# A change to a kernel

A Trainium2 kernel in raw Bass. Each change is traced through the code before it is run; then its result is given, and at the end why.

## The inputs

From the reference program:

~~~python
kernel_name = 'mk_gnn_preln_d2_gnn_r8_50a306'
~~~

The reference program's inputs, by name, type and shape:

~~~text
x: float32 [6250, 128]
src: int32 [106250]
dst: int32 [106250]
edge_attr_128: float32 [106250, 128]
L0_gnn_lin_w: float32 [3, 128, 128]
L0_gnn_lin_b: float32 [3, 128]
L0_gnn_linl_w: float32 [3, 128, 128]
L0_gnn_linl_b: float32 [3, 128]
L0_gnn_linr_w: float32 [3, 128, 128]
L0_gnn_ln_g: float32 [2, 128]
L0_gnn_ln_b: float32 [2, 128]
L1_gnn_msg_w1: float32 [384, 128]
L1_gnn_msg_b1: float32 [128]
L1_gnn_msg_w2: float32 [128, 128]
L1_gnn_msg_b2: float32 [128]
L1_gnn_upd_w1: float32 [256, 128]
L1_gnn_upd_b1: float32 [128]
L1_gnn_upd_w2: float32 [128, 128]
L1_gnn_upd_b2: float32 [128]
~~~

## The kernel

This version passes the check below. Parts that the changes do not touch are left out, as marked.

~~~python
from contextlib import ExitStack
import numpy as np
import concourse.bass as bass
from concourse import mybir
N, D, E = 6250, 128, 106250
P = 128
NT = -(-N // P)
NPAD = NT * P
K = 8
GE = P * K
RING = 4
NG = RING * (-(-E // (GE * RING)))
# ... lines 13 to 16 left out
BW = TB * P
assert NB * TB == NT
EPS = 1e-5
TW = 8
BN = 256
NC = EPAD // P
NCOL = NC + 8
PAIRS = NPAD // (2 * TW)
# ... lines 25 to 30 stand in the diff
F32, BF16, I32, F16 = mybir.dt.float32, mybir.dt.bfloat16, mybir.dt.int32, mybir.dt.float16
ALU, ACT, AX = mybir.AluOpType, mybir.ActivationFunctionType, mybir.AxisListType
C_IOTA, C_BASE, C_NODE, C_ID, C_END = 0, P, P + NT, P + 2 * NT, 2 * P + 2 * NT
MATS = ["lin0", "lin1", "lin2", "wl0", "wl1", "wl2", "wr0", "wr1", "wr2",
        "m_src", "m_dst", "m_edge", "m_w2", "u_x", "u_agg", "u_w2"]
ROWS = ["lin_b0", "lin_b1", "lin_b2", "wl_b0", "wl_b1", "wl_b2", "m_b1", "m_b2", "u_b2"]
# ... lines 37 to 39 left out
def gnn_kernel(nc, x, src, dst, src_c, dst_c, dst_t, dst_g, dst_r, edge_attr, consts, codes, bases,
               mats, rows, cols, out):
    ctx = ExitStack()
    with ctx:
        def sb(name, shape, dt=F32):
            return ctx.enter_context(nc.sbuf_tensor(name, shape, dt))
        def sem(name):
            return ctx.enter_context(nc.semaphore(name))
# ... lines 48 to 54 stand in the diff
        con = sb("con", [P, C_END])
        iota = sb("iota", [P, CODES], F16)
        mat = sb("mat", [P, len(MATS), D])
        col = sb("col", [P, len(COLS)])
        row_parts = sb("row_parts", [P, len(ROWS), D], BF16)
        row_sum = sb("row_sum", [P, P], BF16)
        ub2 = sb("ub2", [P, D])
        ones = sb("ones", [P, P], BF16)
# ... lines 63 to 66 left out
        ends_i = sb("ends_i", [NG, 3, K], I32)
        ends_f = sb("ends_f", [NG, 3, K])
        win_m = sb("win_m", [NG, 2], I32)
        win_s = sb("win_s", [NG, 2], I32)
        win = sb("win", [1, NG, 4], I32)
# ... lines 72 to 85 stand in the diff
        ea = [buf[:, i * GE:(i + 1) * GE] for i in range(2)]
        eat = buf[:, 2 * GE:3 * GE]
# ... lines 88 to 90 left out
        urelu_b = small[:, 0:4, :].rearrange("p t f -> p (t f)")[:, 0:BW]
        flat = rows_g[:, :, :, :].rearrange("p r k f -> p (r k f)")
# ... lines 93 to 108 stand in the diff
        rstd = sb("rstd", [P, 2])
        tmp = tab[1][:, :, :].rearrange("p a n -> p (a n)").bitcast(F32)
# ... lines 111 to 128 left out
        first_f = slot[0][0:1, 0:PAIRS]
        end_f = [slot[0][0:1, i * PAIRS:(i + 1) * PAIRS] for i in (1, 2)]
        steps = own_h[:, 0:14 * 2 * PAIRS].rearrange("p (j t) -> p j t", j=14)
        def pb(name):
# ... lines 133 to 144 stand in the diff
        in_con, in_row, in_mat = sem("in_con"), sem("in_row"), sem("in_mat")
        in_ends, in_edges = sem("in_ends"), sem("in_edges")
        in_x = [sem(f"in_x{b}") for b in range(NB)]
        row_split, rows_split = sem("row_split"), sem("rows_split")
        ready, chain = sem("ready"), sem("chain")
        ends_made, ends_out, ends_in = sem("ends_made"), sem("ends_out"), sem("ends_in")
        scanned, turned_ends, ends_kept = sem("scanned"), sem("turned_ends"), sem("ends_kept")
        stepped, counted, spans = sem("stepped"), sem("counted"), sem("spans")
        b_stats, b_std, b_rstd, b_norm = sem("b_stats"), sem("b_std"), sem("b_rstd"), sem("b_norm")
# ... lines 154 to 162 stand in the diff
        averaged, projected, measured, rooted = (sem(n) for n in ("averaged", "projected", "measured", "rooted"))
        normed, flipped, feat_made, lin_made = (sem(n) for n in ("normed", "flipped", "feat_made", "lin_made"))
# ... lines 165 to 171 stand in the diff
        in_dst, cnt_in, cleared = sem("in_dst"), sem("cnt_in"), sem("cleared")
        x1_in, final_out = sem("x1_in"), sem("final_out")
        idx_in = [sem(f"idx_in{s}") for s in range(RING)]
        gathered = [sem(f"gathered{s}") for s in range(RING)]
        passed = sem("passed")
        e_hot, e_summed, e_added = sem("e_hot"), sem("e_summed"), sem("e_added")
        ea_in = [sem("ea_in0"), sem("ea_in1")]
        dt_in = [sem("dt_in0"), sem("dt_in1")]
        turned, eat_made, hot_t, q_added = sem("turned"), sem("eat_made"), sem("hot_t"), sem("q_added")
        m_done, m_sum, m_relu, msg_used = sem("m_done"), sem("m_sum"), sem("m_relu"), sem("msg_used")
        u_mean, u_proj, u_bias, u_agg, u_prod, u_sum, u_relu, u_out, u_sb = (
            sem("u_" + n) for n in ("mean", "proj", "bias", "agg", "prod", "sum", "relu", "out", "sb"))
        M = {k: mat[:, i, :] for i, k in enumerate(MATS)}
        R = {k: row_parts[:, i, :] for i, k in enumerate(ROWS)}
        C = {k: col[:, i:i + 1] for i, k in enumerate(COLS)}
        ident = con[:, C_ID:C_ID + P]
        def tile(t, i):
            return t[:, bass.ds(i * P, P)]
# ... lines 190 to 197 left out
        def dsts(t, u, w):
            return t[:, bass.ds(u * BN, w)]
        class Step:
# ... lines 201 to 208 left out
            def then(self):
                return Step(self.g + 1, self.like + 1, False)
            def ended(self, lead):
                return self.g + (lead + 1)
            def turn(self):
                return (self.g - (self.par - 2)) * 8
        LEAD = 2
        LAST = Step(3 * NBK - 1, 3 * NBK - 1)
        def run_steps(eng, do):
# ... lines 218 to 224 stand in the diff
                    do(Step(g, g))
        class Windows:
# ... lines 227 to 234 left out
            def load(self, j):
                for i, r in enumerate(self.old):
                    self.eng.reg_mov(r, self.now[4 * (RING - 3 + i // 3) + i % 3])
                self.eng.load(self.now, win[0:1, bass.ds(j * RING, RING), :].rearrange("o g c -> o (g c)"))
            def regs(self, s):
                return self.now[4 * s:4 * s + 3] if s >= 0 else self.old[3 * (s + 3):3 * (s + 3) + 3]
            def of(self, s):
# ... lines 242 to 250 left out
        class Pairs:
            def __init__(self, eng, name):
                self.eng = eng
                self.r = [eng.alloc_register(f"{name}_span{i}") for i in range(8)]
                self.ext = eng.alloc_register(f"{name}_ext")
                self.over = eng.alloc_register(f"{name}_over")
                eng.reg_mov(self.ext, 0)
            def load(self, pair):
                self.eng.load(self.r, span[0:1, bass.ds(pair, 4), :].rearrange("o t c -> o (t c)"))
            def load_one(self, pair):
                self.eng.load(self.r[0:2], span[0:1, bass.ds(pair, 1), :].rearrange("o t c -> o (t c)"))
            def first(self, i):
                return self.eng.snap(self.r[2 * i], min_val=0, max_val=NC)
            def end(self, i):
                return self.eng.snap(self.r[2 * i + 1], min_val=2, max_val=NC + 2)
            def count(self):
                return self.eng.snap(self.ext, min_val=0, max_val=1 << 20)
            def used(self):
                self.eng.reg_add(self.ext, self.ext, 1)
            def load_over(self):
                self.eng.load([self.over], over[0:1, 0:1])
            def is_over(self):
                return self.eng.snap(self.over, min_val=0, max_val=1)
# ... lines 274 to 291 left out
        def _(sp):
# ... lines 293 to 299 left out
            sp.dma_start(base, bases).then_inc(in_con, 16)
            sp.dma_start(row[:, :, :], rows.partition_broadcast(P)).then_inc(in_row, 16)
# ... lines 302 to 312 left out
            def load_adj(s):
                n = s.then()
                sp.wait_ge(summed_up, s.g)
                if s.like == NBK - 1:
# ... lines 317 to 343 stand in the diff
                if NBK - 1 <= s.like < 3 * NBK - 1:
                    load_adj(s)
# ... lines 346 to 354 stand in the diff
                else:
                    sp.wait_ge(kept, s.u + 1)
                    sp.dma_start(node_rows(x1_dram, s.u, s.w), tiles(keep[:, 0:s.w])).then_inc(x1_out, 16)
                    sp.wait_ge(staged, s.u + 1)
                    sp.dma_start(node_rows(table, s.u, s.w), tiles(stage[:, 0:s.w])).then_inc(tab_out, 16)
            run_steps(sp, steps_of)
            store(LAST)
            sp.wait_ge(summed_up, 3 * NBK)
            sp.wait_ge(averaged, LAST.ended(LEAD))
            def group_loads(j, s, again):
                g = j * RING + s
                if again:
                    sp.wait_ge(gathered[s], j * 16 * K)
                    sp.sem_inc(passed, 1)
                sp.dma_start(idx[:, s, :], src[:, bass.ds(g * K, K)]).then_inc(idx_in[s], 16)
                sp.wait_ge(turned, g + 1)
                sp.sem_inc(passed, 1)
# ... lines 372 to 375 left out
                sp.sem_inc(passed, 1)
                sp.dma_start(dtb[s % 2], dst_t[bass.ds(g, 1), :].partition_broadcast(P)).then_inc(dt_in[s % 2], 16)
# ... lines 378 to 384 left out
        def _(pool):
            pool.sem_inc(m_relu, RING)
            pool.wait_ge(ends_made, 1)
            pool.dma_start(ends_dram.rearrange("r (g k) -> g r k", k=K), ends_f[:, :, :]).then_inc(ends_out, 16)
            pool.wait_ge(ends_out, 16)
            pool.dma_start(ends[:, :, 0:NC], ends_dram.rearrange("(o r) c -> o r c", o=1)).then_inc(ends_in, 16)
# ... lines 391 to 404 stand in the diff
            pool.wait_ge(tab_out, 16 * (NBK + 1))
            with pool.Fori(0, SUPER) as j:
                for s in range(RING):
                    pool.wait_ge(m_relu, j * RING + s + 1)
                    pool.wait_ge(idx_in[s], (j + 1) * 16)
                    pool.sem_inc(passed, 1)
# ... lines 411 to 416 left out
        def _(pe):
            w = Windows(pe, "pe")
            pairs = Pairs(pe, "pe")
# ... lines 420 to 430 left out
            def mm(at, lhs, rhs, start, stop):
                return nc.tensor.matmul(at, lhs, rhs, start=start, stop=stop, skip_group_check=True)
# ... lines 433 to 439 left out
            def lin_block(b):
# ... lines 441 to 445 left out
                acc = (ps_h, ps_x)[b % 2]
# ... lines 447 to 482 left out
            pe.wait_ge(spans, 2)
            pairs.load_over()
            def make_pair(pair, i):
# ... lines 486 to 492 stand in the diff
                    if pair == 0:
                        pe.wait_ge(b_split, NB)
                    if pair >= 2:
                        pe.wait_ge(evac, pair - 1)
                else:
                    pe.wait_ge(evac, pair - 1)
# ... lines 499 to 501 left out
                with pe.If(pairs.first(r) + 2 < pairs.end(r)):
                    with pe.Fori(pairs.first(r) + 2, pairs.end(r)):
                        pe.wait_ge(ext_hot, pairs.count() + 1)
                        mm(at[0], ext_lo[:, 0, :], ext_mov[:, 0, :], False, True)
                        mm(at[1], ext_lo[:, 1, :], ext_mov[:, 1, :], False, True).then_inc(ext_used, 1)
                        pairs.used()
                mm(at[1], lo[:, r, 3 * P:4 * P], mov[:, r, 2, :], False, True).then_inc(built, 1)
            def sum_tile(s, t):
# ... lines 510 to 519 stand in the diff
                        pe.wait_ge(up_kept, s.prev.u + 2)
                        pe.sem_inc(passed, 1)
                    with pe.Fori(0, s.w // (2 * TW)) as p:
                        pairs.load_one(s.u * PB + p)
                        for j in range(2):
                            def visit_col():
                                pe.wait_ge(ext_hot, pairs.count() + 1)
                            visit_col()
                            mm(ps_left, ext_lo[:, 0, :], ext_mov[:, 0, :], True, False).then_inc(ext_used, 1)
                            pairs.used()
                            with pe.Fori(pairs.first(0) + (j + 1), pairs.end(0) + j):
                                visit_col()
                                mm(ps_left, ext_lo[:, 0, :], ext_mov[:, 0, :], False, True).then_inc(ext_used, 1)
                                pairs.used()
                            n = pe.snap(leftover, min_val=0, max_val=1 << 20)
                            mm(ps_left[0:1, 0:1], zeros[0:1, 0:1], zeros[0:1, 0:1], False, True) \
# ... lines 536 to 559 stand in the diff
                if s.layer == 2:
                    pe.wait_ge(up_kept, s.u + 1)
                for h in range(s.w // P):
                    last = nc.tensor.transpose(ps_turn[:, h * P:(h + 1) * P], y[:, h * P:(h + 1) * P], ident)
                last.then_inc(flipped, 1)
            def feed(s):
                l = s.layer
# ... lines 567 to 579 left out
            def steps_of(s):
                if s.layer == 0:
                    pe.wait_ge(evac, (s.g + 1) * PB if s.w == BN else PAIRS)
                else:
                    pe.wait_ge(adj_in[s.par], (s.g - (NBK - 1 - s.par)) * 8)
                pe.wait_ge(averaged, s.g + LEAD - 1)
                if s.like == 0:
                    pe.wait_ge(b_split, NB)
                after = {3: project, 7: flip, 10: feed} if s.pairs == PB else {1: project, 3: flip, 5: feed}
                if s.makes:
                    per = -(-(NT - 1) // s.pairs)
                    for i in range(s.pairs):
                        make_pair((s.g + 1) * PB + i, i)
                        for t in range(i * per, min((i + 1) * per, NT - 1)):
                            sum_tile(s, t)
                        if s.prev and i in after:
# ... lines 596 to 606 stand in the diff
                sum_tile(s, NT - 1).then_inc(summed_up, 1)
            for i in range(PB):
                make_pair(i, i)
            run_steps(pe, steps_of)
            project(LAST)
            flip(LAST)
            feed(LAST)
# ... lines 614 to 622 left out
            def sum_visits(window, rows_of, rows_sem, rows_value):
                pe.wait_ge(rows_sem, rows_value)
                pe.sem_inc(passed, 1)
# ... lines 626 to 646 left out
            def edge_products(m, s):
                acc = ps_m[s % 2]
# ... lines 649 to 653 left out
            def node_products(s):
                acc = ps_m[s % 2]
# ... lines 656 to 716 left out
        def _(act):
# ... lines 718 to 734 left out
            for b in range(NB):
# ... lines 736 to 738 left out
                if b == 1:
                    act.wait_ge(turned_ends, 1)
                    nc.scalar.activation(edge_cols, ps_b[:, 0:14], ACT.Copy).then_inc(ends_kept, 1)
# ... lines 742 to 745 left out
            act.wait_ge(xt_out, 16 * NB)
            def keep_pair(pair, i, par, again):
# ... lines 748 to 757 stand in the diff
                    .then_inc(rooted, 1)
            def features(s):
                act.wait_ge(flipped, s.g + 1)
                if s.layer < 2:
                    act.wait_ge(feat_out, (s.g + 1) * 16)
                    nc.scalar.activation(feat[:, 0:s.w], ps_turn[:, 0:s.w], ACT.Identity,
                                         bias=C[f"b{s.layer}"], scale=C[f"g{s.layer}"]).then_inc(feat_made, 1)
                else:
                    nc.scalar.activation(feat[:, 0:s.w], ps_turn[:, 0:s.w], ACT.Relu).then_inc(feat_made, 1)
            def first_part(s):
                act.wait_ge(lin_made, s.g + 1)
                part = dsts(tab[(s.layer + 1) % 2][:, 0, :], s.u, s.w)
                if s.layer < 2:
                    nc.scalar.activation(part, ps_lin[:, 0:s.w], ACT.Relu).then_inc(part_made, 1)
                else:
                    act.wait_ge(tab_out, (s.u + 1) * 16)
                    nc.scalar.activation(stage[:, 0:s.w], ps_lin[:, 0:s.w], ACT.Copy).then_inc(staged, 1)
# ... lines 775 to 782 stand in the diff
                        keep_pair((s.g + 1) * PB + i, i, 1 - s.par, again)
# ... lines 784 to 797 stand in the diff
            def eat_group(m):
                act.wait_ge(turned, m + 3)
                act.wait_ge(m_done, m + 2)
                nc.scalar.activation(eat, ps_t[:, :], ACT.Copy).then_inc(eat_made, 1)
# ... lines 802 to 806 left out
            def update_load(b):
                act.wait_ge(u_agg, b + 1)
                act.sem_inc(passed, 1)
                act.dma_start(tiles(blk(cnt, b)), dram_blk(x1_dram, b)).then_inc(x1_in, 16)
# ... lines 811 to 852 left out
        def _(dve):
            w = Windows(dve, "dve")
            pairs = Pairs(dve, "dve")
# ... lines 856 to 862 left out
            prev = dve.alloc_register("dve_prev")
            leftover = dve.alloc_register("dve_left")
            for r in (visit, qvisit, prev, leftover):
                dve.reg_mov(r, 0)
            dve.sem_inc(e_added, 2)
# ... lines 868 to 875 stand in the diff
            for i in range(3):
                dve.memset(row_sum[32 * i:32 * i + 1, :], 1.0)
            dve.memset(ends, MANY)
# ... lines 879 to 884 stand in the diff
            dve.wait_ge(in_ends, 32)
            by_chunk = [t.rearrange("g (k e) -> g k e", e=P) for t in (dst_g_sb, dst_r_sb)]
# ... lines 887 to 914 left out
            def split_block(b):
                acc = (ps_h, ps_x)[b % 2][:, 0:BW]
                part = [blk(tab[0][:, i, :], b) for i in range(3)]
# ... lines 918 to 920 left out
                dve.tensor_tensor(part[2], rest_b, part[1], ALU.subtract).then_inc(b_split, 1)
            def edge_codes():
                dve.wait_ge(in_edges, 32)
                at, of = two_i, slice(1, NC + 1)
# ... lines 925 to 930 stand in the diff
                link(dve.tensor_scalar(at, src_i, P - 1, None, ALU.bitwise_and))
                link(dve.tensor_tensor(line[:, of], line[:, of], at, ALU.add))
# ... lines 933 to 989 left out
            dve.wait_ge(spans, 2)
# ... lines 991 to 995 left out
            def make_hot(pair, i):
                if i % 4 == 0:
                    pairs.load(pair)
                r = i % 4
# ... lines 1000 to 1010 stand in the diff
                with dve.If(first + 2 < pairs.end(r)):
                    with dve.Fori(first + 2, pairs.end(r)) as c:
                        make_further(c, pair * 2, 2)
            def make_further(c, t, n):
# ... lines 1015 to 1021 stand in the diff
                dve.wait_ge(ext_rel, e + 1)
                for k in range(n):
                    last = make_lo(ext_lo[:, k, :], 0, k, 4)
                last.then_inc(ext_hot, 1)
                pairs.used()
            def make_left(s):
                with dve.If(0 < pairs.is_over()):
                    with dve.Fori(0, s.w // (2 * TW)) as p:
                        pairs.load_one(s.u * PB + p)
                        for j in range(2):
                            with dve.Fori(pairs.first(0) + j, pairs.end(0) + j) as c:
# ... lines 1033 to 1044 stand in the diff
                    at[0] += 1
# ... lines 1046 to 1072 stand in the diff
                dve.sem_inc(passed, 1)
                for h in range(n):
                    last = dve.bn_aggr(mv[:, h, :], st6[:, h, :])
                last.then_inc(measured, 1)
                if s.layer == 2:
                    dve.wait_ge(x1_out, (s.u + 1) * 16)
                    for h in range(n):
                        c = slice(h * P, (h + 1) * P)
# ... lines 1081 to 1087 stand in the diff
                then(dve.reciprocal(rstd[:, 0:n], std[:, 0:n]))
                for h in range(n):
                    c = slice(h * P, (h + 1) * P)
                    last = dve.tensor_scalar(y[:, c], z[:, c], mv[:, h, 0:1], rstd[:, h:h + 1],
# ... lines 1092 to 1098 stand in the diff
                    then(dve.scalar_tensor_tensor(rest[:, 0:s.w], ps_lin[:, 0:s.w], 0.0, part[0],
                                                  ALU.max, ALU.subtract))
                else:
                    then(dve.tensor_tensor(rest[:, 0:s.w], ps_proj[:, 0:s.w], part[0], ALU.subtract))
                then(dve.tensor_scalar(part[1], rest[:, 0:s.w], 1.0, None, ALU.mult))
                dve.tensor_tensor(part[2], rest[:, 0:s.w], part[1], ALU.subtract).then_inc(split, 1)
            def group_windows():
# ... lines 1106 to 1108 left out
                dve.tensor_scalar(win_s[:, 1:2], win_s[:, 1:2], 1.0, None, ALU.add).then_inc(win_made, 1)
                dve.wait_ge(in_dst, 16)
                link(dve.tensor_copy(dst_f[:, :], dst_f[:, :].bitcast(I32)))
            def window_ends():
# ... lines 1113 to 1115 left out
                while step < NG:
                    link(dve.tensor_tensor(least[:, 1 - at, 0:P], least[:, at, 0:P], least[:, at, step:step + P],
                                           ALU.min))
# ... lines 1119 to 1133 stand in the diff
                    split_parts(s.prev)
                if s.like == NBK:
                    group_windows()
                if s.like == 2 * NBK:
                    window_ends()
                make_left(s)
# ... lines 1140 to 1146 stand in the diff
            dve.wait_ge(cleared, 1)
            dve.wait_ge(cnt_in, 16)
            dve.wait_ge(win_done, 1)
            dve.wait_ge(split, LAST.ended(LEAD))
            def add_last(v):
# ... lines 1152 to 1155 left out
                dve.tensor_tensor(a, a, ps_a[:, bass.ds((v + 1) % 2, 1), 0:P], ALU.add).then_inc(e_added, 1)
# ... lines 1157 to 1229 left out
def kernel(x, src, dst, edge_attr_128, L0_gnn_lin_w, L0_gnn_lin_b, L0_gnn_linl_w, L0_gnn_linl_b, L0_gnn_linr_w,
# ... lines 1231 to 1241 left out
    srcs, dsts = flat_src.reshape(NG, P, K), flat_dst.reshape(NG, P, K)
# ... lines 1243 to 1249 left out
    lin, wl, wr = (np.asarray(a).transpose(0, 2, 1) for a in (L0_gnn_lin_w, L0_gnn_linl_w, L0_gnn_linr_w))
# ... lines 1251 to 1280 left out
~~~

## The check

Each version is built for the chip and then run in the instruction-level simulator with its race detector on. The run must end, and the outputs must be finite and agree with the reference within bounds. A version can fail by a data race, a semaphore race, a deadlock, NaN or inf, wrong values, a read of memory that it has not written, or a refusal by the build. The simulator fills memory that was never written with NaN and refuses most reads of bytes that still belong to an earlier tile.

## Change 1, to the kernel above

~~~diff
--- before.py
+++ after.py
@@ -25,6 +25,7 @@
 PB = BN // (2 * TW)
 NBK = -(-NPAD // BN)
 CODES = NT * TW
+WIDE = CODES + TW
 TCOL = 896
 FULL = E // P
 MANY = 1e6
@@ -48,7 +49,7 @@
         table = nc.dram_tensor("table", (NPAD, D), F32).ap()
         x1_dram = nc.dram_tensor("x1_dram", (NPAD, D), F32).ap()
         xt_dram = nc.dram_tensor("xt_dram", (P, NPAD), F32).ap()
-        rc_dram = nc.dram_tensor("rc_dram", (1, NPAD), F32).ap()
+        rc_dram = nc.dram_tensor("rc_dram", (NT, P), F32).ap()
         win_dram = nc.dram_tensor("win_dram", (NG, 2), I32).ap()
         ends_dram = nc.dram_tensor("ends_dram", (3, NC), F32).ap()
         adj_dram = nc.dram_tensor("adj_dram", (NBK, P, NT, BN), BF16).ap()
@@ -72,14 +73,14 @@
         least = sb("least", [1, 2, 2 * P])
         over_f = sb("over_f", [1, 2])
         over = sb("over", [1, 1], I32)
-        ring = sb("ring", [P, 2, NT, BN], BF16)
+        ring = sb("ring", [P, 2, NT + 1, BN], BF16)
         tab = [sb("tab0", [P, 3, NPAD], BF16), sb("tab1", [P, 3, NPAD], BF16)]
         own = sb("own", [P, NPAD])
         rows_g = sb("rows_g", [P, RING, K, D])
         idx = sb("idx", [P, RING, K], I32)
         onehot = sb("onehot", [P, 2, K, P])
         small = sb("small", [P, 13, BN])
-        slot = [ring[:, i, :, :].rearrange("p s n -> p (s n)").bitcast(F32) for i in range(2)]
+        slot = [ring[:, i, 0:NT, :].rearrange("p s n -> p (s n)").bitcast(F32) for i in range(2)]
         agg, cnt = slot
         q_parts = tab[1]
         buf = tab[0][:, :, :].rearrange("p a n -> p (a n)").bitcast(F32)
@@ -93,16 +94,21 @@
         code, line = flat[:, 0:NCOL], flat[:, NCOL:2 * NCOL]
         base = flat[:, 2 * NCOL:2 * NCOL + 2 * PAIRS]
         span = flat[0:1, 2 * NCOL + 2 * PAIRS:2 * NCOL + 4 * PAIRS].bitcast(I32).rearrange("o (t c) -> o t c", c=2)
+        place = flat[:, 2 * NCOL + 4 * PAIRS:3 * NCOL + 4 * PAIRS]
         own_h = own[:, :].bitcast(BF16)
         lo = own_h[:, 0:4 * 512].rearrange("p (s c) -> p s c", s=4)
-        mov = own_h[:, 4 * 512:4 * 512 + 12 * CODES].rearrange("p (s k c) -> p s k c", s=4, k=3)
+        mov = own_h[:, 4 * 512:4 * 512 + 12 * WIDE].rearrange("p (s k c) -> p s k c", s=4, k=3)
         rel = sb("rel", [P, 5, 4])
         ext = onehot[:, :, :, :].rearrange("p s k n -> p (s k n)").bitcast(BF16)
         ext_lo = ext[:, 0:256].rearrange("p (s c) -> p s c", s=2)
-        ext_mov = ext[:, 256:256 + 2 * CODES].rearrange("p (s c) -> p s c", s=2)
-        left = ext[:, 256 + 2 * CODES:256 + 3 * CODES]
-        mean, z, y, feat, rest, keep, stage, *two = (small[:, i, :] for i in range(13))
-        res, xin, rc = two[0:2], two[2:4], two[4:6]
+        ext_mov = ext[:, 256:256 + 2 * WIDE].rearrange("p (s c) -> p s c", s=2)
+        left = ext[:, 256 + 2 * WIDE:256 + 3 * WIDE]
+        left_all = ext[:, 256 + 3 * WIDE:256 + 3 * WIDE + BN]
+        z, y, feat, rest, keep, stage, root, *two = (small[:, i, :] for i in range(11))
+        res, xin = two[0:2], two[2:4]
+        total = small[:, 11:13, :].rearrange("p a n -> p (a n)")[:, 0:BN + 2]
+        rc = sb("rc", [P, NT + 1])
+        degree = sb("degree", [P, 2])
         st6 = sb("st6", [P, 2, 6])
         mv = sb("mv", [P, 2, 2])
         std = sb("std", [P, 2])
@@ -133,12 +139,13 @@
             return ctx.enter_context(nc.psum_tensor(name, [P, GE], F32))
         ps_h, ps_t, ps_x, ps_b = pb("ps_h"), pb("ps_t"), pb("ps_x"), pb("ps_b")
         HB = GE // 2
-        sums = [ps_h[:, 0:BN], ps_h[:, HB:HB + BN]]
-        counts = [ps_h[:, BN:2 * BN], ps_h[:, HB + BN:HB + 2 * BN]]
+        sums = [ps_h[:, i * HB:i * HB + BN] for i in range(2)]
+        degrees = [ps_h[:, i * HB + BN:i * HB + BN + 2] for i in range(2)]
+        totals = [ps_h[:, i * HB:i * HB + BN + 2] for i in range(2)]
         ps_pair = [ps_x, ps_b]
         ps_proj, ps_lin = ps_t[:, 0:BN], ps_t[:, BN:2 * BN]
         ps_turn, ps_up = ps_t[:, HB:HB + BN], ps_t[:, HB + BN:HB + 2 * BN]
-        ps_left = ps_t[:, HB:HB + CODES]
+        ps_left = ps_t[:, HB:HB + WIDE]
         ps_m = [ps_x, ps_b]
         ps_u = {1: ps_x, 2: ps_b, 3: ps_x}
         ps_a = ps_h[:, :].rearrange("p (s c) -> p s c", s=2)
@@ -154,9 +161,9 @@
         b_turn, b_feat, b_lin, b_part, b_split = (sem(n) for n in ("b_turn", "b_feat", "b_lin", "b_part", "b_split"))
         xt_out = sem("xt_out")
         hot, built, evac = sem("hot"), sem("built"), sem("evac")
-        rel_made = sem("rel_made")
+        pooled = sem("pooled")
         ext_hot, ext_used, ext_rel = sem("ext_hot"), sem("ext_used"), sem("ext_rel")
-        left_sum, left_made = sem("left_sum"), sem("left_made")
+        left_sum, left_less, left_made = sem("left_sum"), sem("left_less"), sem("left_made")
         adj_out = [sem("adj_out0"), sem("adj_out1")]
         adj_in = [sem("adj_in0"), sem("adj_in1")]
         summed_up = sem("summed_up")
@@ -165,7 +172,8 @@
         part_made, split, kept, staged, up_kept = (sem(n) for n in ("part_made", "split", "kept", "staged", "up_kept"))
         within = [sem(f"within{i}") for i in range(3)]
         xin_in = [sem("xin_in0"), sem("xin_in1")]
-        rc_in, rc_out = [sem("rc_in0"), sem("rc_in1")], [sem("rc_out0"), sem("rc_out1")]
+        root_made, root_kept = sem("root_made"), sem("root_kept")
+        rc_made, rc_turned, rc_kept, rc_out = sem("rc_made"), sem("rc_turned"), sem("rc_kept"), sem("rc_out")
         res_in = [sem("res_in0"), sem("res_in1")]
         feat_out, tab_out, x1_out = sem("feat_out"), sem("tab_out"), sem("x1_out")
         win_made, win_out, win_in, win_done = sem("win_made"), sem("win_out"), sem("win_in"), sem("win_done")
@@ -218,7 +226,7 @@
             for l in range(3):
                 a, b = l * NBK + 1, (l + 1) * NBK - 2
                 do(Step(a - 1, a - 1))
-                with eng.Fori(0, (b - a) // 2) as i:
+                with nc.Fori(0, (b - a) // 2, engines=[eng.engine], hint_back_edge=True) as i:
                     for d in range(2):
                         do(Step(i * 2 + (a + d), a + 2 + d))
                 for g in (b, b + 1):
@@ -317,27 +325,18 @@
                     sp.wait_ge(adj_out[1], 16 * (NBK // 2))
                 if s.like == NBK:
                     sp.wait_ge(adj_out[0], 16 * (NBK // 2 + 1))
-                sp.dma_start(ring[:, n.par, :, 0:n.w],
+                sp.dma_start(ring[:, n.par, 0:NT, 0:n.w],
                              adj_dram[bass.ds(n.u, 1), :, :, 0:n.w].rearrange("b p s n -> (b p) s n")) \
                     .then_inc(adj_in[n.par], 16)
             def steps_of(s):
                 if s.layer == 0:
                     sp.wait_ge(evac, (s.g + 1) * PB if s.w == BN else PAIRS)
                     sp.dma_start(adj_dram[bass.ds(s.u, 1), :, :, 0:s.w].rearrange("b p s n -> (b p) s n"),
-                                 ring[:, s.par, :, 0:s.w]).then_inc(adj_out[s.par], 16)
+                                 ring[:, s.par, 0:NT, 0:s.w]).then_inc(adj_out[s.par], 16)
                 sp.wait_ge(projected, s.g + LEAD - 1)
                 if s.layer > 0:
                     sp.wait_ge(feat_out, (s.g - NBK + 2) * 16)
                 sp.dma_start(xin[s.par][:, 0:s.w], dsts(xt_dram, s.u, s.w)).then_inc(xin_in[s.par], 16)
-                if s.layer > 0:
-                    if s.first and s.layer == 1:
-                        sp.wait_ge(rc_out[0], 16 * (NBK // 2 + 1))
-                        sp.wait_ge(rc_out[1], 16 * (NBK // 2 + 1))
-                    if s.like == 2 * NBK - 1:
-                        sp.wait_ge(rc_out[0], 16 * (NBK // 2 + 2))
-                    sp.wait_ge(averaged, s.g + LEAD - 1)
-                    sp.dma_start(rc[s.par][:, 0:s.w], dsts(rc_dram, s.u, s.w).partition_broadcast(P)
-                                 .rearrange("p o n -> p (o n)")).then_inc(rc_in[s.par], 16)
                 if s.layer == 2:
                     sp.wait_ge(measured, s.g + LEAD - 1)
                     sp.dma_start(tiles(res[s.par][:, 0:s.w]), node_rows(x, s.u, s.w)).then_inc(res_in[s.par], 16)
@@ -346,9 +345,6 @@
                 if s.prev:
                     store(s.prev)
             def store(s):
-                if s.layer == 0:
-                    sp.wait_ge(averaged, s.ended(LEAD))
-                    sp.dma_start(dsts(rc_dram, s.u, s.w), rc[s.par][0:1, 0:s.w]).then_inc(rc_out[s.par], 16)
                 if s.layer < 2:
                     sp.wait_ge(feat_made, s.g + 1)
                     sp.dma_start(dsts(xt_dram, s.u, s.w), feat[:, 0:s.w]).then_inc(feat_out, 16)
@@ -391,14 +387,35 @@
             pool.wait_ge(in_row, 16)
             split_rows(pool, slice(1, len(ROWS)), rows_split)
             pool.dma_start(dst_f[:, :].bitcast(I32), dst).then_inc(in_dst, 16)
+            pairs = Pairs(pool, "pool")
+            pool.wait_ge(in_con, 48)
+            pool.wait_ge(spans, 2)
+            def place_pair(pair, i):
+                if i % 4 == 0:
+                    pairs.load(pair)
+                r = i % 4
+                if not isinstance(pair, int) or pair >= 4:
+                    pool.wait_ge(built, pair - 3)
+                first = pairs.first(r)
+                pool.tensor_tensor(rel[:, r, 0:3], line[:, bass.ds(first, 3)],
+                                   base[:, bass.ds(pair * 2, 1)].broadcast_to([P, 3]), ALU.subtract) \
+                    .then_inc(pooled, 1)
+            def place_block(pair, n):
+                for i in range(n):
+                    place_pair(pair + i, i)
+            place_block(0, PB)
+            with nc.Fori(1, NBK - 1, engines=[pool.engine]) as b:
+                place_block(b * PB, PB)
+            place_block((NBK - 1) * PB, PAIRS - (NBK - 1) * PB)
+            pool.wait_ge(rc_kept, 1)
+            pool.dma_start(rc_dram, stage[0:NT, 0:P]).then_inc(rc_out, 16)
             pool.wait_ge(win_made, 1)
             pool.dma_start(win_dram, win_s[:, :]).then_inc(win_out, 16)
             pool.wait_ge(win_out, 16)
             pool.dma_start(win[:, :, 0:2], win_dram.rearrange("(o g) c -> o g c", o=1)).then_inc(win_in, 16)
             pool.wait_ge(summed_up, 3 * NBK - 1)
-            pool.wait_ge(rc_out[0], 16 * (NBK // 2 + 2))
-            pool.wait_ge(rc_out[1], 16 * (NBK // 2 + 1))
-            pool.dma_start(cnt, rc_dram.partition_broadcast(P).rearrange("p o n -> p (o n)")).then_inc(cnt_in, 16)
+            pool.wait_ge(rc_out, 16)
+            pool.dma_start(cnt, rc_dram.rearrange("t p -> (t p)").partition_broadcast(P)).then_inc(cnt_in, 16)
             pool.wait_ge(summed_up, 3 * NBK)
             pool.memset(agg, 0.0).then_inc(cleared, 1)
             pool.wait_ge(averaged, LAST.ended(LEAD))
@@ -486,7 +503,7 @@
                 if i % 4 == 0:
                     pairs.load(pair)
                 acc = ps_pair[i % 2]
-                at = [acc[:, 0:CODES], acc[:, HB:HB + CODES]]
+                at = [acc[:, 0:WIDE], acc[:, HB:HB + WIDE]]
                 r = i % 4
                 pe.wait_ge(hot, pair + 1)
                 if isinstance(pair, int):
@@ -510,10 +527,11 @@
                 rhs = ring[:, s.par, t, 0:s.w]
                 for part in range(3):
                     last = mm(sums[s.par][:, 0:s.w], tab[s.layer % 2][:, part, t * P:(t + 1) * P], rhs,
-                              t == 0 and part == 0, t == NT - 1 and part == 2 and s.layer > 0)
-                if s.layer == 0:
-                    last = mm(counts[s.par][:, 0:s.w], ones[:, :], rhs, False, t == NT - 1)
+                              t == 0 and part == 0, t == NT - 1 and part == 2)
                 return last
+            def sum_degrees(s, of):
+                for h in range(s.w // P):
+                    mm(degrees[s.par][:, h:h + 1], of[:, h * P:(h + 1) * P], ones[:, 0:1], False, False)
             def sum_left(s):
                 with pe.If(0 < pairs.is_over()):
                     if s.layer == 2 and s.prev.layer == 2:
@@ -536,24 +554,25 @@
                                 .then_inc(left_sum, 1)
                             pe.wait_ge(left_made, n + 1)
                             at = p * (2 * TW) + j * TW
-                            for t in range(NT):
-                                rhs = left[:, t * TW:(t + 1) * TW]
+                            with pe.Fori(0, NT) as t:
                                 for part in range(3):
-                                    mm(sums[s.par][:, bass.ds(at, TW)],
-                                       tab[s.layer % 2][:, part, t * P:(t + 1) * P], rhs, False, False)
-                                if s.layer == 0:
-                                    mm(counts[s.par][:, bass.ds(at, TW)], ones[:, :], rhs, False, False)
+                                    mm(sums[s.par][:, bass.ds(at, TW)], tile(tab[s.layer % 2][:, part, :], t),
+                                       left[:, bass.ds(t * TW, TW)], False, False)
                             pe.reg_add(leftover, leftover, 1)
+                    if s.layer == 0:
+                        sum_degrees(s, left_all)
             def project(s):
                 l = s.layer
-                pe.wait_ge(averaged, s.ended(LEAD))
+                halves_of = [slice(h * P, (h + 1) * P) for h in range(s.w // P)]
                 pe.wait_ge(xin_in[s.par], s.turn())
                 pe.wait_ge(split, s.g + LEAD)
-                for h in range(s.w // P):
-                    at, c = ps_proj[:, h * P:(h + 1) * P], slice(h * P, (h + 1) * P)
-                    mm(at, mean[:, c], M[f"wl{l}"], True, False)
-                    mm(at, xin[s.par][:, c], M[f"wr{l}"], False, False)
-                    last = mm(at, row_sum[:, :], R[f"wl_b{l}"], False, True)
+                for c in halves_of:
+                    mm(ps_lin[:, c], xin[s.par][:, c], M[f"wr{l}"], True, False)
+                    last = mm(ps_lin[:, c], row_sum[:, :], R[f"wl_b{l}"], False, True)
+                last.then_inc(root_made, 1)
+                pe.wait_ge(averaged, s.ended(LEAD))
+                for c in halves_of:
+                    last = mm(ps_proj[:, c], total[:, c], M[f"wl{l}"], True, True)
                 last.then_inc(projected, 1)
             def flip(s):
                 pe.wait_ge(normed, s.g + 1)
@@ -596,11 +615,16 @@
                             after[i](s.prev)
                 else:
                     for t in range(NT - 1):
+                        if s.like == NBK and t == 40:
+                            pe.wait_ge(rc_made, NBK + 1)
+                            nc.tensor.transpose(ps_left[0:NT, 0:P], rc[:, 0:NT], ident).then_inc(rc_turned, 1)
                         if s.first and t == NT - 3:
                             pe.wait_ge(split, s.g + LEAD - 1)
                         sum_tile(s, t)
                         if t in (8, 24, 36):
                             {8: project, 24: flip, 36: feed}[t](s.prev)
+                if s.layer == 0:
+                    sum_degrees(s, ring[:, s.par, NT, :])
                 sum_left(s)
                 if s.first:
                     pe.wait_ge(split, s.g + LEAD)
@@ -748,10 +772,21 @@
                 if i == 0 and again is not None:
                     act.wait_ge(adj_out[par], again)
                 act.wait_ge(built, pair + 1)
-                got = ps_pair[i % 2][:, :].rearrange("p (k c) -> p k c", k=2)[:, :, 0:CODES]
+                got = ps_pair[i % 2][:, :].rearrange("p (k c) -> p k c", k=2)[:, :, 0:WIDE]
                 nc.scalar.activation(
                     ring[:, par, :, i * 2 * TW:(i + 1) * 2 * TW].rearrange("p s (k t) -> p s k t", k=2),
                     got.rearrange("p k (s t) -> p s k t", t=TW), ACT.Copy).then_inc(evac, 1)
+            def collect(s):
+                n = BN + s.w // P if s.layer == 0 else s.w
+                act.wait_ge(summed_up, s.g + 1)
+                act.wait_ge(projected, s.g + LEAD)
+                if s.layer == 0:
+                    act.wait_ge(rc_made, s.g + 1)
+                nc.scalar.activation(total[:, 0:n], totals[s.par][:, 0:n], ACT.Copy).then_inc(averaged, 1)
+            def keep_root(s):
+                act.wait_ge(root_made, s.g + 1)
+                act.wait_ge(measured, s.g + LEAD)
+                nc.scalar.activation(root[:, 0:s.w], ps_lin[:, 0:s.w], ACT.Copy).then_inc(root_kept, 1)
             def spread(s):
                 act.wait_ge(measured, s.ended(LEAD))
                 nc.scalar.activation(std[:, 0:s.w // P], mv[:, 0:s.w // P, 1], ACT.Sqrt, bias=eps[:, 0:1]) \
@@ -775,8 +810,8 @@
                     nc.scalar.activation(part, ps_proj[:, 0:s.w], ACT.Copy).then_inc(part_made, 1)
                     nc.scalar.activation(dsts(own, s.u, s.w), ps_up[:, 0:s.w], ACT.Copy).then_inc(up_kept, 1)
             def steps_of(s):
-                after = {5: spread, 8: features, 11: first_part} if s.pairs == PB else \
-                    {2: spread, 4: features, 5: first_part}
+                after = {2: collect, 3: keep_root, 5: spread, 8: features, 11: first_part} if s.pairs == PB else \
+                    {0: collect, 1: keep_root, 2: spread, 4: features, 5: first_part}
                 if s.makes:
                     for i in range(s.pairs):
                         again = (s.g + 1 - (1 - s.par)) * 8 if s.like else None
@@ -784,14 +819,22 @@
                         if s.prev and i in after:
                             after[i](s.prev)
                 elif s.prev:
+                    collect(s.prev)
+                    keep_root(s.prev)
                     spread(s.prev)
                     features(s.prev)
                     first_part(s.prev)
+                if s.like == NBK:
+                    act.wait_ge(rc_turned, 1)
+                    nc.scalar.activation(stage[0:NT, 0:P], ps_left[0:NT, 0:P], ACT.Copy).then_inc(rc_kept, 1)
                 if s.like == 2 * NBK:
+                    act.wait_ge(rc_out, 16)
                     act.wait_ge(feat_out, (2 * NBK + 1) * 16)
             for i in range(PB):
                 keep_pair(i, i, 0, None)
             run_steps(act, steps_of)
+            collect(LAST)
+            keep_root(LAST)
             spread(LAST)
             features(LAST)
             first_part(LAST)
@@ -868,8 +911,8 @@
             dve.sem_inc(m_sum, 2)
             for s in (averaged, measured, split):
                 dve.sem_inc(s, LEAD)
-            for s in (*rc_out, x1_out):
-                dve.sem_inc(s, 16)
+            dve.sem_inc(x1_out, 16)
+            dve.sem_inc(rc_made, 1)
             dve.memset(zeros[:, :], 0.0)
             dve.memset(ones[:, :], 1.0)
             link(dve.memset(row_sum[:, :], 0.0))
@@ -879,6 +922,8 @@
             dve.memset(sign[:, 0:1], 2.0 * TW)
             dve.memset(sign[:, 1:2], -2.0 * TW)
             dve.memset(flat[:, 0:2 * NCOL], -1.0)
+            dve.memset(place, -1.0)
+            dve.memset(rc[:, :], 1.0)
             dve.memset(win[:, :, :], 0)
             dve.memset(least[:, :, :], float(NT))
             dve.memset(eps[:, :], EPS).then_inc(ready, 1)
@@ -925,6 +970,7 @@
                 link(dve.tensor_scalar(at, src_i, 7, 3, ALU.arith_shift_right, ALU.logical_shift_left))
                 link(dve.tensor_copy(code[:, of], at))
                 link(dve.tensor_scalar(at, dst_i, TW - 1, None, ALU.bitwise_and))
+                dve.tensor_copy(place[:, of], at)
                 link(dve.tensor_tensor(code[:, of], code[:, of], at, ALU.add))
                 link(dve.tensor_scalar(at, dst_i, 3, 7, ALU.arith_shift_right, ALU.logical_shift_left))
                 link(dve.tensor_copy(line[:, of], at))
@@ -1000,11 +1046,15 @@
                 if not isinstance(pair, int) or pair >= 4:
                     dve.wait_ge(built, pair - 3)
                 first = pairs.first(r)
-                dve.tensor_scalar(rel[:, r, 0:3], line[:, bass.ds(first, 3)], base[:, bass.ds(pair * 2, 1)], None,
-                                  ALU.subtract).then_inc(rel_made, 1)
                 for k in range(3):
-                    dve.tensor_scalar(mov[:, r, k, :], iota[:, :], code[:, bass.ds(first + k, 1)], None, ALU.is_equal)
-                dve.wait_ge(rel_made, pair + 1)
+                    dve.tensor_scalar(mov[:, r, k, 0:CODES], iota[:, :], code[:, bass.ds(first + k, 1)], None,
+                                      ALU.is_equal)
+                dve.tensor_tensor(mov[:, r, :, CODES:WIDE],
+                                  con[:, C_IOTA:C_IOTA + TW].rearrange("p (a t) -> p a t", a=1)
+                                  .broadcast_to([P, 3, TW]),
+                                  place[:, bass.ds(first, 3)].rearrange("p (k a) -> p k a", a=1)
+                                  .broadcast_to([P, 3, TW]), ALU.is_equal)
+                dve.wait_ge(pooled, pair + 1)
                 make_lo(lo[:, r, 0:P], 0, 0, r)
                 make_lo(lo[:, r, P:3 * P], 0, 1, r)
                 make_lo(lo[:, r, 3 * P:4 * P], P, 2, r).then_inc(hot, 1)
@@ -1015,7 +1065,10 @@
                 e = pairs.count()
                 dve.wait_ge(ext_used, e + 1)
                 for k in range(n):
-                    dve.tensor_scalar(ext_mov[:, k, :], iota[:, :], code[:, bass.ds(c + k, 1)], None, ALU.is_equal)
+                    dve.tensor_scalar(ext_mov[:, k, 0:CODES], iota[:, :], code[:, bass.ds(c + k, 1)], None,
+                                      ALU.is_equal)
+                    dve.tensor_scalar(ext_mov[:, k, CODES:WIDE], con[:, C_IOTA:C_IOTA + TW],
+                                      place[:, bass.ds(c + k, 1)], None, ALU.is_equal)
                     last = dve.tensor_scalar(rel[:, 4, k:k + 1], line[:, bass.ds(c + k, 1)],
                                              base[:, bass.ds(t + k, 1)], None, ALU.subtract)
                 last.then_inc(ext_rel, 1)
@@ -1033,12 +1086,21 @@
                                 make_further(c, (s.u * PB + p) * 2 + j, 1)
                             n = dve.snap(leftover, min_val=0, max_val=1 << 20)
                             dve.wait_ge(left_sum, n + 1)
-                            dve.tensor_tensor(left.rearrange("p (s t) -> p s t", t=TW),
-                                              ps_left.rearrange("p (s t) -> p s t", t=TW),
-                                              ring[:, s.par, :, bass.ds(p * (2 * TW) + j * TW, TW)],
-                                              ALU.subtract).then_inc(left_made, 1)
+                            place_of = p * (2 * TW) + j * TW
+                            m = NT + 1 if s.layer == 0 else NT
+                            less = dve.tensor_tensor(
+                                left[:, 0:m * TW].rearrange("p (s t) -> p s t", t=TW),
+                                ps_left[:, 0:m * TW].rearrange("p (s t) -> p s t", t=TW),
+                                ring[:, s.par, 0:m, bass.ds(place_of, TW)], ALU.subtract)
+                            if s.layer == 0:
+                                less.then_inc(left_less, 1)
+                                dve.wait_ge(left_less, n + 1)
+                                dve.tensor_scalar(left_all[:, bass.ds(place_of, TW)], left[:, CODES:WIDE], 1.0, None,
+                                                  ALU.mult).then_inc(left_made, 1)
+                            else:
+                                less.then_inc(left_made, 1)
                             dve.reg_add(leftover, leftover, 1)
-            LINKS = (7, 5, 5)
+            LINKS = (7, 6, 6)
             def links_of(s, before):
                 at = [before]
                 def then(ins):
@@ -1046,27 +1108,26 @@
                     ins.then_inc(within[s.layer], 1)
                     dve.wait_ge(within[s.layer], s.u * LINKS[s.layer] + at[0])
                 return then
-            def average(s):
+            def measure(s):
                 then = links_of(s, 0)
-                got, r = sums[s.par][:, 0:s.w], rc[s.par][:, 0:s.w]
-                dve.wait_ge(summed_up, s.g + 1)
+                n = s.w // P
                 if s.layer == 0:
-                    dve.wait_ge(rc_out[s.par], s.turn())
-                    then(dve.tensor_scalar(r, counts[s.par][:, 0:s.w], 0.5, None, ALU.max))
-                    then(dve.reciprocal(r, r))
-                else:
-                    dve.wait_ge(rc_in[s.par], (s.g - (NBK - 1 - s.par)) * 8)
-                dve.wait_ge(projected, s.g + LEAD)
-                dve.tensor_tensor(mean[:, 0:s.w], got, r, ALU.mult).then_inc(averaged, 1)
-            def measure(s):
-                then = links_of(s, 2 if s.layer == 0 else 0)
-                n = s.w // P
+                    dve.wait_ge(averaged, s.ended(LEAD))
+                    then(dve.tensor_scalar(degree[:, 0:n], total[:, BN:BN + n], 0.5, None, ALU.max))
+                    dve.reciprocal(rc[:, bass.ds(s.u * 2, n)], degree[:, 0:n]).then_inc(rc_made, 1)
+                    dve.wait_ge(rc_made, s.g + 2)
                 dve.wait_ge(projected, s.ended(LEAD))
+                dve.wait_ge(root_kept, s.g + 1)
+                for h in range(n):
+                    c = slice(h * P, (h + 1) * P)
+                    last = dve.scalar_tensor_tensor(z[:, c], ps_proj[:, c], rc[:, bass.ds(s.u * 2 + h, 1)],
+                                                    root[:, c], ALU.mult, ALU.add)
+                then(last)
                 if s.layer < 2:
-                    then(dve.tensor_scalar(z[:, 0:s.w], ps_proj[:, 0:s.w], 0.0, None, ALU.max))
+                    then(dve.tensor_scalar(z[:, 0:s.w], z[:, 0:s.w], 0.0, None, ALU.max))
                 else:
                     dve.wait_ge(res_in[s.par], (s.g - (2 * NBK - 2 + s.par)) * 8)
-                    then(dve.tensor_tensor(z[:, 0:s.w], ps_proj[:, 0:s.w], res[s.par][:, 0:s.w], ALU.add))
+                    then(dve.tensor_tensor(z[:, 0:s.w], z[:, 0:s.w], res[s.par][:, 0:s.w], ALU.add))
                 for h in range(n):
                     last = dve.bn_stats(st6[:, h, :], z[:, h * P:(h + 1) * P])
                 then(last)
@@ -1081,7 +1142,7 @@
                         last = dve.tensor_tensor(keep[:, c], z[:, c], ub2[:, :], ALU.add)
                     last.then_inc(kept, 1)
             def normalise(s):
-                then = links_of(s, 4 if s.layer == 0 else 2)
+                then = links_of(s, 4 if s.layer == 0 else 3)
                 n = s.w // P
                 dve.wait_ge(measured, s.ended(LEAD))
                 dve.wait_ge(rooted, s.g + 1)
@@ -1092,7 +1153,7 @@
                                              ALU.subtract, ALU.mult)
                 last.then_inc(normed, 1)
             def split_parts(s):
-                then = links_of(s, 5 if s.layer == 0 else 3)
+                then = links_of(s, 5 if s.layer == 0 else 4)
                 part = [dsts(tab[(s.layer + 1) % 2][:, i, :], s.u, s.w) for i in range(3)]
                 dve.wait_ge(part_made, s.g + 1)
                 if s.layer < 2:
@@ -1119,15 +1180,13 @@
                     step, at = 2 * step, 1 - at
                 dve.tensor_copy(win[:, :, 2], least[:, at, 0:NG]).then_inc(win_done, 1)
             def steps_of(s):
-                after = {2: average, 5: measure, 7: normalise} if s.pairs == PB else \
-                    {0: average, 2: measure, 3: normalise}
+                after = {5: measure, 7: normalise} if s.pairs == PB else {2: measure, 3: normalise}
                 if s.makes:
                     for i in range(s.pairs):
                         make_hot((s.g + 1) * PB + i, i)
                         if s.prev and i in after:
                             after[i](s.prev)
                 else:
-                    average(s.prev)
                     measure(s.prev)
                     normalise(s.prev)
                 if s.prev:
@@ -1140,7 +1199,6 @@
             for i in range(PB):
                 make_hot(i, i)
             run_steps(dve, steps_of)
-            average(LAST)
             measure(LAST)
             normalise(LAST)
             split_parts(LAST)
~~~

### Trace

1. The diff in order.
   - WIDE = 400. rc_dram becomes (49, 128). ring gains slice NT, and slot uses 0:NT.
   - flat gains place. mov, ext_mov and left widen, and left_all, total, rc and degree are new. small is re-cut with root in place of mean.
   - ps_h gives sums, degrees and totals. ps_left is 400 wide.
   - Semaphores: rel_made and the rc pairs go; pooled, left_less, root_made/root_kept, rc_made/rc_turned/rc_kept and a single rc_out come.
   - run_steps uses nc.Fori. SP loses the rc traffic.
   - Pool computes rel, stores rc_dram and fills cnt.
   - PE: degrees, a dynamic left loop, project in two parts, and a transpose of rc.
   - ACT: collect, keep_root and the rc copy.
   - DVE: place, wide mov, left_less, and measure without average.

2. Sizes. NT=49, NBK=25, PAIRS=392, NC=832, NCOL=840. place is 3248:4088 of flat's 4096. mov ends at 2048+4800=6848 of own_h's 12544. left_all ends at 1712 of ext's 4096. small holds 7 names plus 4 in two, and total takes rows 11 and 12, 258 of 512 columns. rc's last block writes column 48 of 50. Growth is about 1.2 KiB, and the full total cannot be formed because allocations are left out.

3. Pool's rel. Does a rewrite overtake DVE's make_lo? For pair 4, `pool.wait_ge(built, pair - 3)` needs built 1, so PE consumed pair 0's lo, which DVE made after reading rel slot 0. The loops cover 0..15, 16..383 and 384..391, so pooled reaches 392. DVE waits `pooled, pair + 1`. `spans` covers the span loads, and all operands are in SBUF, so GpSimd may take them. It holds.

4. place. `dve.tensor_copy(place[:, of], at)` has no link, and `at` is rewritten later. The linked code add comes after it on the same queue, which the Trainium skill describes as strict FIFO, and is waited on. The memset to -1 covers the borders. It closes.

5. Degrees. sums[0] is columns 0:256 of one bank, degrees 256:258 of the same bank. Tile 0, part 0 starts the group and clears the bank's bits, so the first degree matmul overwrites; left_all then adds. `sum_tile(s, NT - 1).then_inc(summed_up, 1)` comes after both. ring slice NT is filled by keep_pair (50 slices of 8) and guarded by evac. The last block, width 128, copies 257 columns; 128:256 hold old written data that nobody uses.

6. total and averaged. collect(g) waits summed_up g+1, projected g+2 and, in layer 0, rc_made g+1, so both readers of the previous total are done. PE's `averaged, s.g + LEAD - 1` still protects sums of step g-2. The initial 2 comes from DVE, and ACT's first increment follows hot, built and summed_up, so it is ordered after. rc_made starts at 1 and reaches 26 = NBK+1 after block 24, which step 25 measures after project at t=8, before t=40.

7. Links. Layer 0: degree 1, z 2, relu 3, stats 4, reciprocal 5, split 6 and 7; LINKS 7. Layers 1 and 2: z 1, relu or residual 2, stats 3, reciprocal 4, split 5 and 6; LINKS 6. The counts agree. scalar_tensor_tensor has one PSUM input, with root and rc in SBUF.

8. project against keep_root. ps_t is [P, 1024] F32, two 2 KiB banks. `ps_proj, ps_lin = ps_t[:, 0:BN], ps_t[:, BN:2 * BN]` are bytes 0..1023 and 1024..2047, both in the first bank. PE now writes ps_lin, raises root_made, waits `averaged, s.ended(LEAD)`, then writes ps_proj. ACT runs collect, which raises averaged, then keep_root, which waits `root_made, s.g + 1` and `measured, s.g + LEAD` and reads ps_lin. Is ACT's read ordered with PE's ps_proj write?

9. Block g=0, in step 1. PE does the two root matmul pairs: root_made = 1. ACT's collect completes: averaged = 3, just what PE needs. ACT passes root_made 1 and measured 2 (its initial value) and starts `nc.scalar.activation(root[:, 0:s.w], ps_lin[:, 0:s.w], ACT.Copy)`. PE has passed averaged 3 and starts `mm(ps_proj[:, c], total[:, c], M[f"wl{l}"], True, True)`. Both touch the first bank of ps_t on all 128 partitions.

10. Does some wait close it? root_kept is awaited only by DVE in measure, after projected. In makes steps with `s.pairs == PB`, ACT's collect follows keep_pair 2 and keep_root follows keep_pair 3, while PE's project follows pair 3; PE waits nothing from keep_root before ps_proj. `measured` concerns block g-1. Block g=30 has the same chain with collect and keep_root adjacent on ACT, so the two begin nearly together. The last block, g=74, repeats it. The Trainium skill on PSUM states that a TensorE write and a ScalarE read in one bank and quadrant collide, even at disjoint columns, and that nothing arbitrates. So the pair is unordered.

11. The rest. The rc transpose at t=40 writes the second bank of ps_t; features(24) came before it if feed waits feat_made (that line is left out). The next flip waits normed, hence rooted, which ACT raises after the rc copy. With over set, sum_left of step 25 could write ps_left without waiting rc_kept, but that branch needs is_over, and its data are not shown. stage is reused only after `rc_out, 16`. cnt lands in slot 1 after summed_up 74, past step 73, its last user.

12. Weighing. No cycle shows: project(g) needs collect(g), which needs only earlier work. Values, shapes and writers agree. The fault met first is step 9's bank conflict, from the first block and in all 75. The forecast is a PSUM conflict between PE's ps_proj matmul and ACT's root copy.

Verdict before the run: it fails with a data race (chance of passing: 13 in 100).

### Result

The version failed with a data race.

~~~text
PsumBankConflict: PSUM bank conflict (core 0): Activation READ(ps_t) and the earlier PE WRITE(ps_t) both use PSUM bank 2, partitions 0-31, and nothing orders them: the earlier instruction is PE instruction #536 and engine Activation is only synchronized with PE instructions through #534.
Prior Instruction I-3262 :  PE Matmult out=[dt.float32@ps_t_set+128:[[1024, 128], [1, 128]]] in=[dt.float32@mat_set+384:[[2048, 128], [1, 128]], dt.float32@small_set+2944:[[3328, 128], [1, 128]]] start_tensor_calc=True stop_tensor_calc=True tile_size=(128, 128) tile_position=(0, 0)  update:S[projected]++1
Current Instruction I-11758 : ACT Activation wait:S[measured]>=R[Activation_tmp_11727] out=[dt.float32@small_set+1536:[[3328, 128], [1, 256]]] in=[dt.float32@ps_t_set+256:[[1024, 128], [1, 256]], 0, 1, 0] func=ActivationFunctionType.Copy  update:S[root_kept]++1
~~~

## Trying a fix

Step 9 found it: I-3262, PE #536, writes `ps_proj` (+128) and raises `projected`; I-11758 reads `ps_lin` (+256) in bank 2. ACT knows PE only through #534. PE must await `root_kept` before `ps_proj`. Step 11's `ps_left` overwrite similarly needs `rc_kept`.

~~~diff
--- before.py
+++ after.py
@@ -535,4 +535,6 @@
             def sum_left(s):
                 with pe.If(0 < pairs.is_over()):
+                    if s.like == NBK:
+                        pe.wait_ge(rc_kept, 1)
                     if s.layer == 2 and s.prev.layer == 2:
                         pe.wait_ge(up_kept, s.prev.u + 2)
@@ -572,4 +574,5 @@
                 last.then_inc(root_made, 1)
                 pe.wait_ge(averaged, s.ended(LEAD))
+                pe.wait_ge(root_kept, s.g + 1)
                 for c in halves_of:
                     last = mm(ps_proj[:, c], total[:, c], M[f"wl{l}"], True, True)
~~~

Each `ps_proj` write now follows ACT's read of the same bank. No cycle appears: `keep_root` needs `root_made`, already raised, the previous block's `measured`, and pairs that PE built before `project`. The `rc_kept` wait follows `rc_turned` on PE. Counts are one per block. The remaining risk is a fault hidden behind the first, such as the last layer 0 block's read of columns 128:256 after its bank's bits were cleared. Chance of passing: 77 in 100.

The patched version passed the check.

The run confirms the `root_kept` wait; the patched version was not run on a chip. The patch cures the fault and gives up the overlap of ACT's root copy with the `ps_proj` matmuls; the change's other parts stay. The `rc_kept` wait acts inside the `is_over` branch, which no printed run shows taken, and no run tested that hunk alone. That this wait closes no cycle rests also on left-out lines: ACT's rc copy comes after `first_part`, which waits for `lin_made`, and no printed line raises it. The forecast's doubt about columns 128:256 brought no failure.

## Why change 1 failed

A kernel has to guard PSUM with semaphores by bank and 32-partition quadrant, not by address, as the Trainium skill's PSUM page states. Before the change each half of `ps_proj` was built as one group, with no root read inside it.

A run on the chip would be spoiled if the two overlap: the page measures `PSUM_COLLISION` and mostly wrong reads, even at disjoint columns.

The trace in hindsight. The forecast of failure was right. Step 8 decided it by placing `ps_proj` and `ps_lin` in one bank, and steps 9 and 10 showed that no wait joins the read to the write. Step 11 rested in part on the left-out lines of `feed`. Its other doubt, that `sum_left` of step 25 may write `ps_left` without waiting for `rc_kept`, is met in the patched version by a wait ahead of those writes, though no printed run shows that branch taken.

To carry over. When a change adds or moves an access to PSUM, work out the bank and the 32-partition quadrants of each slice. Then check that a chain of waits orders any two accesses by different engines, reads included, that share a bank and a quadrant, whatever their columns.
